# A change to a kernel

A Trainium2 kernel in raw Bass. Each change is traced through the code before it is run; then its result is given, and at the end why.

## The inputs

The reference program's inputs, by name, type and shape:

~~~text
x: float32 [6250, 256]
src: int32 [106250]
dst: int32 [106250]
edge_attr_256: float32 [106250, 256]
L0_gnn_W1: float32 [256, 512]
L0_gnn_b1: float32 [512]
L0_gnn_bn_gamma: float32 [512]
L0_gnn_bn_beta: float32 [512]
L0_gnn_W2: float32 [512, 256]
L0_gnn_b2: float32 [256]
L0_gnn_ln_w: float32 [256]
L0_gnn_ln_b: float32 [256]
L0_gnn_gn_w: float32 [256]
L0_gnn_gn_b: float32 [256]
L0_gnn_gn_ms: float32 [256]
L0_mix_W_qkv: float32 [256, 768]
L0_mix_b_qkv: float32 [768]
L0_mix_W_out: float32 [256, 256]
L0_mix_b_out: float32 [256]
L0_ffn_router_w: float32 [8, 256]
L0_ffn_w1: float32 [8, 682, 256]
L0_ffn_w2: float32 [8, 256, 682]
L0_ffn_w3: float32 [8, 682, 256]
~~~

## The kernel

This version passes the check below. Parts that the changes do not touch are left out, as marked.

~~~python
import math
from contextlib import ExitStack
import concourse.bass as bass
from concourse import mybir
F32 = mybir.dt.float32
F16 = mybir.dt.float16
I32 = mybir.dt.int32
ALU = mybir.AluOpType
ACT = mybir.ActivationFunctionType
AX = mybir.AxisListType
N = 6250
C = 256
E = 106250
CB = C // 128
TR = 125
# ... lines 16 to 20 left out
EB = 1024
EK = EB // 128
NB = -(-E // EB)
# ... lines 24 to 44 left out
NP = 128
PT = -(-N // NP)
LASTN = N - (PT - 1) * NP
MANY = 1024.0
ROW = C + 4
EPS = 1e-5
# ... lines 51 to 56 stand in the diff
    for part in (slice(0, SPLIT), slice(SPLIT, TR)):
        eng.dma_start(out[part], in_[part]).then_inc(sem, 16)
def moved(n, h):
    return (n - h) * (MOVED // 2)
class K:
    pass
def pairs(eng, n, body):
    for h in range(2):
        body(h, h)
    if n // 2 > 1:
        with eng.Fori(1, n // 2) as i:
# ... lines 68 to 71 left out
def first_two(n):
    return isinstance(n, int) and n < 2
def the_first(n):
    return isinstance(n, int) and n == 0
def build(nc, A, out):
    k = K()
    with ExitStack() as ctx:
        k.nc, k.A, k.out = nc, A, out
        k.sem = lambda name: ctx.enter_context(nc.semaphore(name))
        k.psum = [ctx.enter_context(nc.psum_tensor(f"bank{i}", [128, 512], F32)) for i in range(8)]
        def sb(name, shape, dt=F32, where=ctx):
            return where.enter_context(nc.sbuf_tensor(name, shape, dt))
        k.sb = sb
        k.xn_d = nc.dram_tensor("xn_rows", (N, C), F32, kind="Internal").ap()
# ... lines 86 to 90 left out
        k.ones = sb("ones", [128, 128])
# ... lines 92 to 99 left out
        with ExitStack() as big:
            k.UTn = sb("node_sum", [128, PT + 1, C], F32, big)
            k.UT = k.UTn[:, :, :].rearrange("p t c -> p (t c)")[:, 0:CB * N].rearrange("p (b n) -> p b n", b=CB)
            with ExitStack() as mid:
                k.XNT = sb("xnT", [128, PT, CB, NP], F32, mid)
# ... lines 105 to 125 left out
def tables(k, st):
    k.src = k.sb("src_table", [128, NB, EK], I32, st)
    k.dstl = k.sb("dst_in_window", [128, NB, EK], F32, st)
    k.dstp = k.sb("dst_partition", [128, NB, EK], F32, st)
    k.btile = k.sb("window_tile", [1, NB], I32, st)
    k.here = k.sb("in_first_tile", [128, NB], F32, st)
    k.next = k.sb("in_second_tile", [128, NB], F32, st)
# ... lines 133 to 139 stand in the diff
    k.iota = k.sb("iota_window", [128, WIN], F32, st)
    k.GA = [k.sb(f"gathered{h}", [128, EK, C], F32, st) for h in range(2)]
    k.g_in = [k.sem(f"gathered_in{h}") for h in range(2)]
    k.strays = k.sb("stray_count", [1, 1], I32, st)
# ... lines 144 to 153 stand in the diff
    NG = PT // G
    ON_ACT = 3
    NX_BUF = 3
    BANKS = 4
    STEPS = [(g, min(2, G - g)) for g in range(0, G, 2)]
    NS = len(STEPS)
    X = [sb(f"x_in{h}", [128, G, C], F32, st) for h in range(NX_BUF)]
# ... lines 161 to 171 left out
    outside = sb("outside_window", [128, NB, EK], F32, st)
    wrapped = sb("past_tile_end", [128, NB, EK], F32, st)
    rank = sb("partition_rank", [128, 1], F32, st)
    wqkv = sb("w_qkv", [128, CB, 3 * C], F32, st)
    bq_row = sb("b_qkv_rows", [128, 3 * C], F32, st)
    b_out_row = sb("b_out_rows", [128, C], F32, st)
    bv_col = sb("b_v", [128, CB], F32, st)
    bv_wide = sb("b_v_wide", [128, CB, 128], F32, st)
# ... lines 180 to 185 stand in the diff
    xn_st, blank, tr_full, tr_free = sem("xn_stored"), sem("node_sum_blank"), sem("tr_full"), sem("tr_free")
    tab_in, w_in = sem("tables_in"), sem("weights_in")
    tab_f, dst_turned, src_turned, base_ready, base_full, src_ready, dst_local, seen_out, dst_ready = (sem(n) for n in (
        "tables_as_floats", "dst_turned", "src_turned", "window_base_ready", "window_base_full", "src_table_ready",
        "dst_local_ready", "seen_masked", "dst_table_ready"))
# ... lines 191 to 193 left out
    valid = lambda n, g: rows_of(tile(n, g))
    with nc.Block() as block:
        @block.sync
        def _(sp):
            def load(n):
# ... lines 199 to 201 left out
                x, rows = X[n % NX_BUF], A["x"][n * G * NP:min(N, (n + 1) * G * NP), :]
                if n < NG - 1:
                    sp.dma_start(x[:, :, :], rows.rearrange("(g p) c -> p g c", g=G)).then_inc(x_in[n % NX_BUF], 16)
                else:
                    full = (G - 1) * NP
                    sp.dma_start(x[:, 0:G - 1, :], rows[0:full, :].rearrange("(g p) c -> p g c", g=G - 1)).then_inc(x_in[n % NX_BUF], 16)
                    sp.dma_start(x[0:LASTN, G - 1, :], rows[full:full + LASTN, :]).then_inc(x_in[n % NX_BUF], 16)
# ... lines 209 to 212 left out
            for to, name in ((dsti, "dst"), (srci, "src")):
# ... lines 214 to 219 left out
            sp.dma_start(k.wout[:, :, :], t("L0_mix_W_out").rearrange("(b p) n -> p b n", p=128)).then_inc(w_in, 16)
# ... lines 221 to 227 left out
        def _(act):
            act.wait_ge(k.consts, k.CONST)
            for n in range(NG):
# ... lines 231 to 240 left out
                for s, (g, w) in enumerate(STEPS):
# ... lines 242 to 244 left out
                    if v == NP:
                        act.activation(k.XNT[:, tile(n, g):tile(n, g) + w, :, :].rearrange("p t b n -> p (t b n)"),
                                       bank[m % BANKS][:, 0:w * C], ACT.Copy).then_inc(tr_free, 1)
                    else:
                        act.activation(k.XNT[:, tile(n, g), :, 0:v],
                                       bank[m % BANKS][:, 0:C].rearrange("p (b n) -> p b n", b=CB)[:, :, 0:v], ACT.Copy).then_inc(tr_free, 1)
        @block.gpsimd
        def _(pool):
            pool.memset(k.ident[:, :], 0.0)
            pool.memset(k.ones[:, :], 1.0).then_inc(k.consts, 1)
# ... lines 255 to 259 left out
            pool.memset(k.UTn[:, PT - 1:PT + 1, :], 0.0).then_inc(blank, 1)
# ... lines 261 to 263 left out
            def store(n):
                pool.wait_ge(xn_dve, n + 1)
                pool.wait_ge(xn_act, n + 1)
                rows, t = k.xn_d[n * G * NP:min(N, (n + 1) * G * NP), :], n * G
                if n < NG - 1:
                    pool.dma_start(rows.rearrange("(g p) c -> p g c", g=G), k.UTn[:, t:t + G, :]).then_inc(xn_st, 16)
                else:
                    full = (G - 1) * NP
                    pool.dma_start(rows[0:full, :].rearrange("(g p) c -> p g c", g=G - 1), k.UTn[:, t:t + G - 1, :]).then_inc(xn_st, 16)
                    pool.dma_start(rows[full:full + LASTN, :], k.UTn[0:LASTN, t + G - 1, :]).then_inc(xn_st, 16)
            for n in range(5):
                store(n)
            pool.wait_ge(dst_local, 1)
            pool.affine_select(out=k.dstl[:, NB - 1, :], in_=k.dstl[:, NB - 1, :], compare_op=ALU.is_ge, fill=0.5,
                               base=-SEEN, pattern=[[1, EK]], channel_multiplier=EK).then_inc(seen_out, 1)
            for n in range(5, NG):
# ... lines 280 to 286 stand in the diff
                h, x = n % 2, X[n % NX_BUF]
                dve.wait_ge(x_in[n % NX_BUF], 16 * (n // NX_BUF + 1) + (16 if n == NG - 1 else 0))
                for g in range(G):
                    dve.bn_stats(stats[h][:, g, :], x[:, g, :])
                dve.drain()
# ... lines 292 to 311 left out
            def bases():
# ... lines 313 to 319 left out
                dve.tensor_scalar(k.btile[:, :], basei[0:1, 0, :], NP.bit_length() - 1, None, ALU.arith_shift_right)
                dve.tensor_scalar(basei[0:1, 1, :], basei[0:1, 0, :], NP - 1, None, ALU.bitwise_and)
# ... lines 322 to 324 left out
                for j in range(2):
                    dve.tensor_copy(k.src[:, :, 4 * j:4 * j + 4].rearrange("p b k -> p k b"),
                                    bank[6 + j][:, 0:4 * NB].rearrange("p (k b) -> p k b", k=4)).then_inc(src_ready, 1)
            def centred():
# ... lines 329 to 333 left out
                for b in range(CB):
                    last = dve.tensor_scalar(bv_wide[:, b, :], k.ones[:, :], bv_col[:, b:b + 1], None, ALU.mult)
# ... lines 336 to 339 left out
                for b in range(CB):
                    dve.tensor_scalar(k.wqv[:, b, 0:C], wqkv[:, b, 0:C], msum[:, 0, b:b + 1], None, ALU.subtract)
                    dve.tensor_scalar(k.wk[:, b, :], wqkv[:, b, C:2 * C], msum[:, 1, b:b + 1], None, ALU.subtract)
                dve.tensor_scalar(k.brow[:, 0:C], bq_row[0:1, 0:C], msum[0:1, 0, CB:CB + 1], None, ALU.subtract)
                dve.tensor_scalar(k.bk[:, :], bq_row[:, C:2 * C], msum[:, 1, CB:CB + 1], None, ALU.subtract)
            def locals_():
                dve.wait_ge(base_full, 1)
                first = lambda j: bank[4][:, j * NB:(j + 1) * NB]
                dve.tensor_tensor(k.dstl[:, :, :], k.dstl[:, :, :], first(0).unsqueeze(2).to_broadcast([128, NB, EK]), ALU.subtract).then_inc(dst_local, 1)
                dve.tensor_scalar(k.here[:, :], first(1), rank[:, :], None, ALU.is_le)
                dve.tensor_scalar(k.next[:, :], first(1), rank[:, :], None, ALU.is_gt)
# ... lines 351 to 353 left out
                dve.tensor_tensor(k.dstp[:, :, :], k.dstl[:, :, :], first(1).unsqueeze(2).to_broadcast([128, NB, EK]), ALU.add)
# ... lines 355 to 358 left out
                dve.tensor_scalar(wrapped[:, :, :], k.dstp[:, :, :], float(NP), float(-NP), ALU.is_ge, ALU.mult)
# ... lines 360 to 367 left out
            def products():
# ... lines 369 to 371 left out
                dve.tensor_copy(k.wqv[:, :, C:2 * C], both)
                dve.tensor_copy(k.bvo[:, :], bank[7][:, 0:C])
                dve.tensor_tensor(k.brow[:, C:2 * C], bank[7][0:1, 0:C], b_out_row[0:1, :], ALU.add)
                dve.drain()
                for b in range(CB):
                    d = k.wqv[:, b, C + b * 128:C + (b + 1) * 128]
                    dve.tensor_tensor(d, d, k.ident[:, :], ALU.add)
            for n, work in enumerate((None, table_floats, bases, centred, turned_weights, locals_, products)):
                norm(n)
                if work:
                    work()
        @block.tensor
        def _(pe):
            pe.wait_ge(k.consts, k.CONST)
            def turn(n):
                pe.wait_ge(xn_dve, n + 1)
                pe.wait_ge(xn_act, n + 1)
                for s, (g, w) in enumerate(STEPS):
                    m = n * NS + s
                    if m >= BANKS:
                        pe.wait_ge(tr_free, m - BANKS + 1)
                    for i in range(w):
                        v = valid(n, g + i)
                        for b in range(CB):
                            last = pe.transpose(bank[m % BANKS][:, i * C + b * NP:i * C + b * NP + v],
                                                k.UTn[0:v, tile(n, g + i), b * 128:(b + 1) * 128], k.ident[0:v, 0:v])
                    last.then_inc(tr_full, 1)
            def table_turns():
                for rows, at, done, count in ((dstf, 4, dst_turned, 1), (srcf, 6, src_turned, 2)):
                    pe.wait_ge(tab_f, count)
                    for e in range(EK):
                        last = pe.transpose(bank[at + e // 4][:, (e % 4) * NB:(e % 4 + 1) * NB],
                                            rows[:, :].rearrange("b (p k) -> b k p", k=EK)[:, e, :], k.ident[0:NB, 0:NB])
                    last.then_inc(done, 1)
            def base_rows():
                pe.wait_ge(base_ready, 1)
                for j in range(2):
                    last = pe.matmul(bank[4][:, j * NB:(j + 1) * NB], k.ones[0:1, :], basef[0:1, j, :], start=True, stop=True)
# ... lines 410 to 418 left out
            def weight_products():
                pe.wait_ge(wv_copied, 2)
                pe.wait_ge(bv_ready, 1)
                for b in range(CB):
                    for c in range(CB):
                        pe.matmul(bank[6][:, b * C:(b + 1) * C], wvT[:, c, b * 128:(b + 1) * 128], k.wout[:, c, :],
                                  start=c == 0, stop=c == CB - 1)
                for c in range(CB):
                    last = pe.matmul(bank[7][:, 0:C], bv_wide[:, c, :], k.wout[:, c, :], start=c == 0, stop=c == CB - 1)
                last.then_inc(wvo_full, 1)
            for n, work in enumerate((None, table_turns, base_rows, None, weight_products, None, None)):
                turn(n)
                if work:
                    work()
# ... lines 433 to 440 stand in the diff
    K2 = [sb(f"key_squared{h}", [128, C], F32, st) for h in three]
    KS = [sb(f"key_sum{h}", [128, 1], F32, st) for h in three]
# ... lines 443 to 456 stand in the diff
    knorm = sb("key_norms", [128, CB], F32, st)
    KW = sb("kv_out_weights", [128, CB, C], F32, st)
    WINP, KP, MP, NRM = k.psum[0:2], k.psum[2:4], k.psum[4:6], k.psum[6]
    QV, QTP, TP = k.psum[2:5], k.psum[5], k.psum[6:8]
    STRAY = k.psum[7]
    ea_in = [sem(f"edge_attr_in{h}") for h in three]
    xt_in = [sem(f"rows_in_{h}") for h in two]
    r_out = [sem(f"residual_out{h}") for h in two]
    added, relu_done, win_full, evac = (sem(n) for n in (
        "edges_added", "relu_done", "window_full", "window_added"))
    kp_full, kb_done, k2_done, rs_done, k4_done, kv_used = (sem(n) for n in (
        "key_psum_full", "key_done", "key_squared_done", "row_scaled_done", "key_fourth_done", "key_rows_used"))
    kx_copied, kx_turned, kxt_copied, norm_std, kw_full, kw_ready = (sem(n) for n in (
        "key_by_node_copied", "key_by_node_turned", "key_by_nodeT_copied", "key_norm_std", "kv_out_full", "kv_out_ready"))
# ... lines 471 to 480 stand in the diff
    def second_pass(b):
        t = b - P2
        return t if 0 <= t < PT else None
    def is_tile(t):
        return 0 <= t < PT
    with nc.Block() as block:
        @block.sync
        def _(sp):
            def load(b):
# ... lines 490 to 492 left out
                sp.dma_start(EA[b % 3][:, :, :], A["edge_attr_256"][lo:lo + EB, :].rearrange("(p k) c -> p k c", k=EK)).then_inc(ea_in[b % 3], 16)
            def rows(t, again):
                v, n = rows_of(t), t + (PT if again else 0)
                if n >= 2:
                    if n - 2 < PT:
                        sp.wait_ge(rs_done, n - 1)
                    else:
                        sp.wait_ge(r_done, n - 2 - PT + 1)
                src = A["x"] if again else k.xn_d
                sp.dma_start(XT[n % 2][0:v, :], src[t * NP:t * NP + v, :]).then_inc(xt_in[n % 2], 16)
            def store(t):
                v = rows_of(t)
                sp.wait_ge(r_done, t + 1)
                sp.dma_start(k.r_d[t * NP:t * NP + v, :], RT[t % 2][0:v, :]).then_inc(r_out[t % 2], 16)
            load(0)
            load(1)
            for b in range(NB):
                if b + 2 < NB:
                    load(b + 2)
                if is_tile(b - P1):
                    rows(b - P1, False)
                if is_tile(b - P2):
                    rows(b - P2, True)
                if is_tile(b - P2 - 2):
                    store(b - P2 - 2)
            for t in range(NB - P2 - 2, PT):
                store(t)
            sp.wait_ge(r_out[0], 16 * ((PT + 1) // 2))
            sp.wait_ge(r_out[1], 16 * (PT // 2))
# ... lines 522 to 540 stand in the diff
                    if b + 1 < NB:
                        select(b + 1, e)
                    last = dve.tensor_tensor(ea[:, e, :], ga[:, e, :], ea[:, e, :], ALU.add)
                last.then_inc(added, 1)
            def into_tiles(b):
                dve.wait_ge(win_full, b + 1)
                if b > 0:
                    dve.wait_ge(evac, b)
                at = dve.value_load(k.btile[0:1, b:b + 1], min_val=0, max_val=PT - 1)
                for j, here in enumerate((k.here, k.next)):
                    u = k.UTn[:, bass.ds(at + j, 1), :].rearrange("p a c -> p (a c)")
                    last = dve.scalar_tensor_tensor(u, WINP[b % 2][:, 0:C], here[:, b:b + 1], u, ALU.mult, ALU.add)
                last.then_inc(evac, 1)
            def key(t):
                v, h = rows_of(t), t % 2
                dve.wait_ge(kp_full, t + 1)
                if t >= 2:
                    dve.wait_ge(k2_done, t - 1)
                dve.tensor_tensor(KB[h][0:v, :], KP[h][0:v, 0:C], k.bk[0:v, :], ALU.add).then_inc(kb_done, 1)
            def scaled(t):
                v, h = rows_of(t), t % 2
# ... lines 562 to 566 left out
                dve.reciprocal(VS[h][0:v, C:C + 1], KT[0:v, :])
                dve.drain()
                dve.wait_ge(xt_in[h], 16 * (t // 2 + 1))
                dve.tensor_scalar(VS[h][0:v, 0:C], XT[h][0:v, :], VS[h][0:v, C:C + 1], None, ALU.mult).then_inc(rs_done, 1)
            def finish_keys():
                dve.wait_ge(stray_full, 1)
                dve.tensor_copy(k.strays[:, :], STRAY[0:1, 0:1]).then_inc(stray_out, 1)
                dve.wait_ge(kv_used, PT)
                for q in range(CB):
                    dve.tensor_copy(KX[:, q, :], MP[q][:, 0:C + 1])
                dve.tensor_copy(nrow[:, :], NRM[0:1, 0:C]).then_inc(kx_copied, 1)
                dve.wait_ge(kx_turned, 1)
                dve.tensor_copy(KXT[:, :, :], KP[0][:, :].rearrange("p (b c) -> p b c", b=CB)).then_inc(kxt_copied, 1)
# ... lines 580 to 586 left out
                for q in range(CB):
                    dve.scalar_tensor_tensor(KW[:, q, :], k.bvo[:, :], KX[:, q, C:C + 1], KP[1][:, q * C:(q + 1) * C], ALU.mult, ALU.add)
# ... lines 589 to 592 left out
            def residual(t):
                v, h = rows_of(t), t % 2
                n = t + PT
# ... lines 596 to 607 left out
                if t >= 2:
                    dve.wait_ge(r_out[h], 16 * (t // 2))
                dve.scalar_tensor_tensor(RT[h][0:v, :], TP[h][0:v, 0:C], QD[h][0:v, :], XT[n % 2][0:v, :], ALU.mult, ALU.add)
                dve.drain()
                dve.tensor_tensor(RT[h][0:v, :], RT[h][0:v, :], QV[t % 3][0:v, C:2 * C], ALU.add).then_inc(r_done, 1)
            for e in range(EK):
# ... lines 614 to 621 stand in the diff
                    key(b - P1)
                if is_tile(b - P1 - 1):
# ... lines 624 to 630 stand in the diff
        def _(act):
            def relu(b):
                act.wait_ge(added, b + 1)
                act.activation(EA[b % 3][:, :, :], EA[b % 3][:, :, :], ACT.Relu).then_inc(relu_done, 1)
            def squared(t):
                v = rows_of(t)
# ... lines 637 to 639 left out
                act.activation(K2[t % 3][0:v, :], KB[t % 2][0:v, :], ACT.Square, accum_out=KS[t % 3][0:v, :]).then_inc(k2_done, 1)
            def fourth(t):
                v, h = rows_of(t), t % 2
# ... lines 643 to 646 left out
                act.activation(K4[h][0:v, :], K2[t % 3][0:v, :], ACT.Square, scale=VS[h][0:v, C:C + 1]).then_inc(k4_done, 1)
            def query(t):
                v, h = rows_of(t), t % 2
                act.wait_ge(qv_full, t + 1)
# ... lines 651 to 653 left out
                act.activation(Q2[h][0:v, :], QV[t % 3][0:v, 0:C], ACT.Square, accum_out=QS[0:v, t:t + 1]).then_inc(q2_done, 1)
            def query_fourth(t):
                v, h = rows_of(t), t % 2
# ... lines 657 to 659 left out
                act.activation(Q4[0:v, :], Q2[h][0:v, :], ACT.Square, accum_out=QF[0:v, t:t + 1]).then_inc(q4_done, 1)
            def query_turned(t):
                v, h = rows_of(t), t % 2
                act.wait_ge(qt_full, t + 1)
                if t >= 2:
                    act.wait_ge(t_full, t - 1)
                act.activation(Q2T[h][:, :, 0:v], QTP[:, 0:C].rearrange("p (b n) -> p b n", b=CB)[:, :, 0:v], ACT.Copy).then_inc(q2t_done, 1)
            def query_norm(t):
# ... lines 668 to 679 stand in the diff
                if is_tile(b - P1):
                    squared(b - P1)
                if is_tile(b - P1 - 1):
                    fourth(b - P1 - 1)
                if b == FIN:
                    act.wait_ge(kx_turned, 1)
                    act.activation(knorm[:, :], NRM[:, C:C + CB], ACT.Sqrt).then_inc(norm_std, 1)
            for t in range(NB - P2 - 1, PT):
                query_fourth(t)
                query_turned(t)
                query_norm(t)
# ... lines 691 to 712 stand in the diff
                pe.wait_ge(kx_copied, 1)
                pe.wait_ge(kb_done, PT)
                for q in range(CB):
                    for c in range(CB):
                        pe.transpose(KP[0][:, c * C + q * 128:c * C + (q + 1) * 128], KX[:, q, c * 128:(c + 1) * 128], k.ident[:, :])
                for q in range(CB):
                    last = pe.matmul(NRM[:, C + q:C + q + 1], nrow[0:1, q * 128:(q + 1) * 128], k.ones[0:1, 0:1], start=True, stop=True,
                                     skip_group_check=True)
                last.then_inc(kx_turned, 1)
                pe.wait_ge(kxt_copied, 1)
                for q in range(CB):
                    for c in range(CB):
# ... lines 725 to 770 stand in the diff
    GA = sb("stray_gathered", [128, EK, C], F32, st)
    MSG = sb("stray_message", [128, EK, C], F32, st)
    SEL = sb("stray_select", [128, EK, NP], F32, st)
    IDX = sb("stray_src", [128, EK], I32, st)
    dsti = sb("stray_dst_table", [128, NB, EK], I32, st)
    dst = sb("stray_dst", [128, NB, EK], F32, st)
    outside = sb("stray_outside", [128, NB, EK], F32, st)
    local = sb("stray_dst_in_tile", [128, EK], F32, st)
    dst_in, ea_in, g_in, idx_ready = (sem(n) for n in ("stray_dst_in", "stray_edge_attr_in", "stray_gathered_in", "stray_index_ready"))
    begun, sel_done, sums_full = (sem(n) for n in ("stray_gathers_begun", "stray_select_done", "stray_sums_full"))
    SUM = k.psum[0]
    def batches(eng, body):
        with eng.Fori(0, NB - 1) as b:
            body(b, b * EB)
        body(NB - 1, LAST)
    with nc.Block() as block:
        @block.sync
        def _(sp):
            there_are = sp.value_load(k.strays[0:1, 0:1], min_val=0, max_val=E)
            with sp.If(there_are > 0):
                sp.dma_start(dsti[:, 0:NB - 1, :], A["dst"][0:(NB - 1) * EB].rearrange("(b p k) -> p b k", p=128, k=EK)).then_inc(dst_in, 16)
                sp.dma_start(dsti[:, NB - 1, :], A["dst"][LAST:E].rearrange("(p k) -> p k", k=EK)).then_inc(dst_in, 16)
                def load(b, lo):
                    sp.wait_ge(idx_ready, b + 1)
                    sp.dma_start(EA[:, :, :], A["edge_attr_256"][bass.ds(lo, EB), :].rearrange("(p k) c -> p k c", k=EK)).then_inc(ea_in, 16)
                batches(sp, load)
        @block.gpsimd
        def _(pool):
            there_are = pool.value_load(k.strays[0:1, 0:1], min_val=0, max_val=E)
            with pool.If(there_are > 0):
                def gather(b, lo):
                    pool.wait_ge(idx_ready, b + 1)
                    pool.sem_inc(begun, 1)
                    for e in range(EK):
                        pool.indirect_dma_start(
                            out=GA[:, e, :], out_offset=None, in_=k.xn_d[:, :],
                            in_offset=bass.IndirectOffsetOnAxis(ap=IDX[:, e:e + 1], axis=0)).then_inc(g_in, 16)
                batches(pool, gather)
        @block.vector
        def _(dve):
            there_are = dve.value_load(k.strays[0:1, 0:1], min_val=0, max_val=E)
            with dve.If(there_are > 0):
# ... lines 813 to 824 left out
                def batch(b, lo):
                    dve.tensor_copy(IDX[:, :], k.src[:, bass.ds(b, 1), :].rearrange("p a k -> p (a k)")).then_inc(idx_ready, 1)
                    dve.tensor_copy(local[:, :], dst[:, bass.ds(b, 1), :].rearrange("p a k -> p (a k)"))
                    dve.wait_ge(ea_in, b * 16 + 16)
                    dve.wait_ge(g_in, b * (16 * EK) + 16 * EK)
                    dve.tensor_tensor(MSG[:, :, :], GA[:, :, :], EA[:, :, :], ALU.add)
# ... lines 831 to 833 left out
                    with dve.Fori(0, PT) as t:
                        for e in range(EK):
                            last = dve.tensor_scalar(SEL[:, e, :], k.iota[:, 0:NP], local[:, e:e + 1], None, ALU.is_equal)
                        last.then_inc(sel_done, 1)
                        dve.drain()
                        dve.tensor_scalar(local[:, :], local[:, :], float(NP), None, ALU.subtract)
                        dve.wait_ge(sums_full, b * PT + t + 1)
                        w = k.UTn[:, bass.ds(t, 1), :].rearrange("p a c -> p (a c)")
# ... lines 842 to 845 left out
        def _(pe):
            there_are = pe.value_load(k.strays[0:1, 0:1], min_val=0, max_val=E)
            with pe.If(there_are > 0):
                def batch(b, lo):
                    with pe.Fori(0, PT) as t:
                        pe.wait_ge(sel_done, b * PT + t + 1)
                        for e in range(EK):
                            last = pe.matmul(SUM[:, 0:C], SEL[:, e, :], MSG[:, e, :], start=e == 0, stop=e == EK - 1)
                        last.then_inc(sums_full, 1)
                batches(pe, batch)
def gnn_mlp_stage(k, st):
    nc, sb, sem, A = k.nc, k.sb, k.sem, k.A
    UP = 2 * NP
# ... lines 859 to 880 left out
    TP = k.psum[6:8]
# ... lines 882 to 897 left out
    with nc.Block() as block:
# ... lines 899 to 931 left out
        def _(pe):
            pe.wait_ge(w_in, 32)
            def turn(c, h):
                if c > 1:
                    pe.wait_ge(ut_done, c - 1)
                for b in range(CB):
                    for j in range(-(-width(c) // NP)):
                        last = pe.transpose(TP[h][:, b * UP + j * NP:b * UP + (j + 1) * NP],
                                            k.UTn[:, 2 * c + j, b * 128:(b + 1) * 128], k.ident[:, :])
                last.then_inc(ut_full, 1)
# ... lines 942 to 951 left out
            turn(0, 0)
            for c in range(NU):
                if c + 1 < NU:
                    turn(c + 1, 1 - c % 2)
# ... lines 956 to 965 left out
            for n, w in ((0, 2), (1, 2)):
                pe.wait_ge(gsum_in, n + 1)
                pe.matmul(GP[:, n * 2:n * 2 + w], k.ones[:, :], tmp[:, n, 0:w], start=True, stop=True).then_inc(gsum_out, 1)
        @block.scalar
        def _(act):
            act.wait_ge(col_in, 16 * 9)
            def weight_high(n):
# ... lines 973 to 976 left out
                act.activation(PARTS[m][:, 0, :], RAW[m][:, :], ACT.Copy, scale=SW).then_inc(wt_hi, 1)
# ... lines 978 to 989 left out
            def activate(c, h):
                if not first_two(c):
# ... lines 992 to 1120 left out
def residual_stage(k, st):
    nc, sb, sem = k.nc, k.sb, k.sem
    G = 5
    NG = NT // G
    two = range(2)
    Z = [sb(f"activatedT{h}", [128, G, CB, TR], F32, st) for h in two]
    R = [sb(f"residual_in{h}", [TR, G, C], F32, st) for h in two]
    XN = [sb(f"tokens{h}", [TR, G, C], F32, st) for h in two]
    XT = [sb(f"tokensT{h}", [128, G, CB, TR], F32, st) for h in two]
# ... lines 1130 to 1132 left out
    r_in = [sem(f"residual_rows_in{h}") for h in two]
    x1_out, tok_out = [sem(f"x1_out{h}") for h in two], [sem(f"token_rows_out{h}") for h in two]
# ... lines 1135 to 1140 left out
    with nc.Block() as block:
        @block.sync
        def _(sp):
            def move(n, h):
                rows = bass.ds(n * (G * TR), G * TR)
                if not first_two(n):
                    sp.wait_ge(x1_out[h], moved(n, h))
                    sp.wait_ge(tok_out[h], moved(n, h))
                move_rows(sp, R[h][:, :, :], k.r_d[rows, :].rearrange("(g p) c -> p g c", g=G), r_in[h])
            pairs(sp, NG, move)
        @block.gpsimd
        def _(pool):
            def store(n, h):
                rows = bass.ds(n * (G * TR), G * TR)
                pool.wait_ge(x1_done, n + 1)
                pool.sem_inc(k.pool_turn, 1)
                move_rows(pool, k.acc_d[rows, :].rearrange("(g p) c -> p g c", g=G), R[h][:, :, :], x1_out[h])
                pool.wait_ge(xn_done, n + 1)
                pool.sem_inc(k.pool_turn, 1)
                move_rows(pool, k.tok_d[rows, 0:C].rearrange("(g p) c -> p g c", g=G), XN[h][:, :, :], tok_out[h])
            pairs(pool, NG, store)
            for h in two:
# ... lines 1163 to 1165 left out
        def _(act):
            def activate(n, h):
                for g in range(G):
                    for b in range(CB):
                        last = act.activation(Z[h][:, g, b, :], k.UT[:, b, bass.ds(n * (G * TR) + g * TR, TR)], ACT.Relu,
                                              scale=k.gsc[:, b:b + 1], bias=k.gbi[:, b:b + 1])
                last.then_inc(z_done, 1)
            def logits(n):
                act.wait_ge(lg_full, n + 1)
                act.activation(k.LG[:, bass.ds(n * G, G), :], LP[0:TR, 0:G * NX].rearrange("p (g e) -> p g e", g=G),
                               ACT.Copy).then_inc(lg_done, 1)
            def rest(n, h, more):
# ... lines 1178 to 1182 left out
                for g in range(G):
                    act.wait_ge(xt_full, n * G + g + 1)
                    act.activation(XT[h][:, g, :, :], XP[g % 2][:, 0:CB * TR].rearrange("p (b n) -> p b n", b=CB),
                                   ACT.Copy).then_inc(xt_free, 1)
                if not the_first(n):
# ... lines 1188 to 1194 left out
            with act.Fori(1, NG // 2 - 1) as i:
                for h in two:
# ... lines 1197 to 1201 left out
        def _(pe):
            def turn(n, h):
                pe.wait_ge(z_done, n + 1)
                if not the_first(n):
                    pe.wait_ge(x1_done, n)
                for g in range(G):
                    for b in range(CB):
                        last = pe.transpose(zp(g)[:, b * 128:(b + 1) * 128], Z[h][:, g, b, :], k.ident[:, :])
                last.then_inc(zt_full, 1)
# ... lines 1211 to 1217 left out
            def rest(n, h, more):
                if more:
                    turn(n + 1, 1 - h)
                if not the_first(n):
# ... lines 1222 to 1229 left out
            turn(0, 0)
            rest(0, 0, True)
            rest(1, 1, True)
            with pe.Fori(1, NG // 2 - 1) as i:
                for h in two:
# ... lines 1235 to 1239 left out
        def _(dve):
            def norm(n, h):
# ... lines 1242 to 1259 left out
                if not first_two(n):
# ... lines 1261 to 1278 left out
def dispatch_stage(k, st, W, te, tef, used):
    nc, sb, sem, A = k.nc, k.sb, k.sem, k.A
    two = range(2)
    GP = 5
    NG = NT * 2 // GP
    LANE = [sb(f"slot_lane_select{h}", [TR, GP, 128], F32, st) for h in two]
    COL = [sb(f"slot_column_token{h}", [TR, GP, SLOTS], F32, st) for h in two]
# ... lines 1286 to 1289 left out
    run = [T(f"running{h}", [128, NT, NX]) for h in two]
    cnt = [T(f"expert_ends{h}", [128, NX]) for h in two]
# ... lines 1292 to 1303 left out
    with nc.Block() as block:
# ... lines 1305 to 1331 left out
        def _(pe):
# ... lines 1333 to 1336 left out
            pe.matmul(k.psum[7][:, 0:NT * NX], k.ones[0:TR, :], flat, start=True, stop=True).then_inc(ranks, 1)
# ... lines 1338 to 1463 left out
def expert_stage(k, st, W, te, tef, used, lo, hi):
    nc, NTILES = k.nc, hi - lo
    sb = lambda name, *a: k.sb(f"{name}_{lo}", *a)
    sem = lambda name: k.sem(f"{name}_{lo}")
    two = range(2)
# ... lines 1469 to 1471 left out
    XG = [sb(f"rows{h}", [128, TB, ROW], F32, st) for h in two]
    X16 = [sb(f"rowsT_parts{h}", [128, 2, CB, TT], F16, st) for h in two]
    SIL = [sb(f"silu{s}", [128, 512], F32, st) for s in two]
    GF = [sb(f"gated{s}", [128, 512], F32, st) for s in two]
    G16 = [sb(f"gated_parts{h}", [128, 2, HB * TT], F16, st) for h in two]
    YS = [sb(f"expert_out{h}", [128, TB, C], F32, st) for h in two]
    gate = sb("row_gates", [128, NTILES + 1, TB], F32, st)
    gd = sb("gate_terms", [128, 2, TB], F32, st)
    xg_in = [sem(f"rows_in{h}") for h in two]
    xt_full, x_hi, x_done = sem("rowsT_full"), sem("rowsT_high"), sem("rowsT_done")
    h_full, silu_done, g_done, g_hi, g_lo = (sem(n) for n in ("hidden_step_full", "silu_done", "gated_done", "gated_high", "gated_low"))
    y_full, y_done, added, landed, pe_turn, act_turn, g_blank = (sem(n) for n in (
# ... lines 1484 to 1489 left out
    def tiles(eng, body):
        body(0, 0, False, False)
        body(1, 1, False, True)
        if NTILES // 2 > 1:
            with eng.Fori(1, NTILES // 2) as i:
                for h in two:
# ... lines 1496 to 1498 left out
    def w(e, part, lo, n):
        return W[:, bass.ds(e, 1), part:part + 1, lo:lo + n].rearrange("q a b n -> q (a b n)")
# ... lines 1501 to 1504 left out
    with nc.Block() as block:
        @block.sync
        def _(sp):
            with reached(sp):
                sp.wait_ge(added, 16 * TB * NTILES)
        @block.gpsimd
        def _(pool):
            with reached(pool):
                for h in two:
                    pool.memset(G16[h][:, :, (HB - 1) * TT:HB * TT], 0.0).then_inc(g_blank, 1)
                def gather(i):
                    pool.wait_ge(x_done, i + 1)
                    for t in range(TB):
                        at = (lo + i) * TB + t
                        pool.indirect_dma_start(out=XG[i % 2][:, t, :], out_offset=None, in_=k.tok_d[:, :],
                                                in_offset=bass.IndirectOffsetOnAxis(ap=k.row_of[:, at:at + 1], axis=0)).then_inc(xg_in[i % 2], 16)
                def add(i):
                    pool.wait_ge(y_done, i + 3)
                    if i > 0:
                        pool.wait_ge(added, i * (16 * TB))
                    pool.sem_inc(landed, 1)
                    for t in range(TB):
                        at = (lo + i) * TB + t
                        pool.indirect_dma_start(out=k.acc_d[:, :], out_offset=bass.IndirectOffsetOnAxis(ap=k.sum_of[:, at:at + 1], axis=0),
                                                in_=YS[i % 2][:, t, :], in_offset=None, compute_op=ALU.add).then_inc(added, 16)
                for i in range(3):
                    gather(i)
                for i in range(NTILES + 2):
                    if i >= 2:
                        add(i - 2)
                    if i + 3 <= NTILES:
                        gather(i + 3)
        @block.tensor
        def _(pe):
            with reached(pe):
                def turn(i, h):
                    pe.wait_ge(xg_in[h], (i - h) * (8 * TB) + 16 * TB)
                    pe.wait_ge(x_done, i + 2)
                    for b in range(CB):
                        for t in range(TB):
                            last = pe.transpose(XP[:, b * TT + t * 128:b * TT + (t + 1) * 128], XG[h][:, t, b * 128:(b + 1) * 128], k.ident[:, :])
                    last.then_inc(xt_full, 1)
# ... lines 1547 to 1577 left out
                expert_of = lambda i: pe.value_load(te[0:1, bass.ds(i + lo, 1)], min_val=0, max_val=NX - 1)
                turn(0, 0)
                def tile(i, h, _, before):
                    e = expert_of(i)
                    eb = expert_of(i - 1) if before else None
                    for s in range(SN):
                        hidden(i, h, s, e)
                        if s == 0:
                            turn(i + 1, 1 - h)
# ... lines 1587 to 1591 left out
        def _(act):
            with reached(act):
                def rows_high(i, h):
                    act.wait_ge(xt_full, i + 1)
                    act.activation(X16[h][:, 0, :, :], XP[:, :].rearrange("p (b n) -> p b n", b=CB), ACT.Copy, scale=SX).then_inc(x_hi, 1)
                def step(i, h, s):
# ... lines 1598 to 1603 left out
                    for at, cols, tail in halves(s):
                        last = act.activation(G16[h][at, 0, s * 512 + cols.start:s * 512 + cols.stop], GF[r][at, cols], ACT.Copy)
                    last.then_inc(g_hi, 1)
                def out(i, h):
# ... lines 1608 to 1610 left out
                    for t in range(TB):
                        act.activation(YS[h][:, t, :], YP[h][:, t * C:(t + 1) * C], ACT.Copy,
                                       scale=gate[:, bass.ds(i, 1), t:t + 1].rearrange("p a t -> p (a t)"))
# ... lines 1614 to 1702 left out
~~~

## The check

Each version is built for the chip and then run in the instruction-level simulator with its race detector on. The run must end, and the outputs must be finite and agree with the reference within bounds. A version can fail by a data race, a semaphore race, a deadlock, NaN or inf, wrong values, a read of memory that it has not written, or a refusal by the build. The simulator fills memory that was never written with NaN and refuses most reads of bytes that still belong to an earlier tile.

## Change 1, to the kernel above

~~~diff
--- before.py
+++ after.py
@@ -51,6 +51,7 @@
 EPS_DIV = 1e-7
 EPS_NORM = 1e-12
 SX, SW, SG = 64.0, 256.0, 16.0
+AHEAD = 3
 SPLIT = TR // 16 * 16
 MOVED = 32
 def move_rows(eng, out, in_, sem):
@@ -133,7 +134,6 @@
     k.wk = k.sb("w_k", [128, CB, C], F32, st)
     k.wqv = k.sb("w_q_and_v_out", [128, CB, 2 * C], F32, st)
     k.wvo = k.sb("w_v_out", [128, CB, C], F32, st)
-    k.wout = k.sb("w_out", [128, CB, C], F32, st)
     k.bk = k.sb("b_k_rows", [128, C], F32, st)
     k.bvo = k.sb("b_v_out_rows", [128, C], F32, st)
     k.brow = k.sb("b_q_and_out_row", [1, 2 * C], F32, st)
@@ -144,10 +144,10 @@
     k.stray_col = k.sb("stray_counts", [128, 1], F32, st)
 def rows_of(t):
     return min(NP, N - t * NP)
-def gather(k, pool, b, h):
+def gather(k, pool, b, rows, done):
     for e in range(EK):
-        pool.indirect_dma_start(out=k.GA[h][:, e, :], out_offset=None, in_=k.xn_d[:, :],
-                                in_offset=bass.IndirectOffsetOnAxis(ap=k.src[:, b, e:e + 1], axis=0)).then_inc(k.g_in[h], 16)
+        pool.indirect_dma_start(out=rows[:, e, :], out_offset=None, in_=k.xn_d[:, :],
+                                in_offset=bass.IndirectOffsetOnAxis(ap=k.src[:, b, e:e + 1], axis=0)).then_inc(done, 16)
 def layernorm_stage(k, st):
     nc, sb, sem, A = k.nc, k.sb, k.sem, k.A
     G = 7
@@ -180,6 +180,7 @@
     wvT = sb("w_vT", [128, CB, C], F32, st)
     msum = sb("mean_sums", [128, 2, CB + 1], F32, st)
     rw = sb("router_w", [NX, C], F32, st)
+    k.wout = sb("w_out", [128, CB, C], F32, st)
     x_in = [sem(f"x_in_{h}") for h in range(NX_BUF)]
     var_done, std_done, scale_done, xn_dve, xn_act = (sem(n) for n in (
         "ln_var_done", "ln_std_done", "ln_scale_done", "xn_done_vector", "xn_done_scalar"))
@@ -280,7 +281,7 @@
                 store(n)
             pool.wait_ge(src_ready, 2)
             pool.wait_ge(xn_st, 16 * (NG + 1))
-            gather(k, pool, 0, 0)
+            gather(k, pool, 0, k.GA[0], k.g_in[0])
         @block.vector
         def _(dve):
             def norm(n):
@@ -433,8 +434,10 @@
 def edge_mix_stage(k, st):
     nc, sb, sem, A = k.nc, k.sb, k.sem, k.A
     two, three = range(2), range(3)
+    LATER = 2
     EA = [sb(f"edge_attr{h}", [128, EK, C], F32, st) for h in three]
-    GA, g_in = k.GA, k.g_in
+    GA = [*k.GA, sb("gathered2", [128, EK, C], F32, st)]
+    g_in = [*k.g_in, sem("gathered_in2")]
     SEL = [sb(f"dst_select{h}", [128, EK, NP], F32, st) for h in three]
     XT = [sb(f"rows_in{h}", [128, C], F32, st) for h in two]
     KB = [sb(f"key{h}", [128, C], F32, st) for h in two]
@@ -443,14 +446,14 @@
     KT = sb("key_sum_shifted", [128, 1], F32, st)
     VS = [sb(f"row_scaled{h}", [128, C + 1], F32, st) for h in two]
     K4 = [sb(f"key_fourth{h}", [128, C], F32, st) for h in two]
-    Q2 = [sb(f"query_squared{h}", [128, C], F32, st) for h in two]
-    Q4 = sb("query_fourth", [128, C], F32, st)
-    Q2T = [sb(f"query_squaredT{h}", [128, CB, NP], F32, st) for h in two]
+    Q2, Q4 = K2[0:2], K2[2]
+    Q2T = [K4[h][:, :].rearrange("p (b n) -> p b n", b=CB) for h in two]
     QS = sb("query_sums", [128, PT], F32, st)
     QF = sb("query_fourth_sums", [128, PT], F32, st)
     QN = sb("query_norms", [128, PT], F32, st)
     QD = [sb(f"query_scale{h}", [128, 1], F32, st) for h in two]
-    RT = [sb(f"residual_tile{h}", [128, C], F32, st) for h in two]
+    RT = KB
+    XS = [sb(f"node_rowsT{h}", [128, CB, NP], F32, st) for h in two]
     KX = sb("key_by_node", [128, CB, C + 1], F32, st)
     KXT = sb("key_by_nodeT", [128, CB, C], F32, st)
     nrow = sb("key_norm_row", [1, C], F32, st)
@@ -471,10 +474,14 @@
     qv_full, q2_done, q4_done, qn_done, qt_full, q2t_done, t_full, r_done = (sem(n) for n in (
         "query_value_full", "query_squared_done", "query_fourth_done", "query_norm_done", "queryT_full", "queryT_done",
         "mix_full", "residual_done"))
+    xs_done = sem("node_rowsT_copied")
     stray_full, stray_out = sem("strays_summed"), sem("strays_copied")
-    RUN = 2
     P1, P2 = 1, PT + 5
     FIN = PT + 3
+    SIX = 6
+    KEY_END = (P1 + PT - 1) // SIX * SIX
+    ASK_BEGIN = -(-(P2 + 3) // SIX) * SIX
+    ASK_END = (P2 + PT - 1) // SIX * SIX
     def first_pass(b):
         t = b - P1
         return t if 0 <= t < PT else None
@@ -522,19 +529,17 @@
         @block.gpsimd
         def _(pool):
             for b in range(1, NB):
-                if b % RUN == 0:
-                    pool.wait_ge(g_in[(b - 1) % 2], 16 * EK * ((b - 1) // 2 + 1))
-                if b >= 2:
-                    pool.wait_ge(added, b - 1)
-                gather(k, pool, b, b % 2)
+                if b >= AHEAD:
+                    pool.wait_ge(added, b - AHEAD + 1)
+                gather(k, pool, b, GA[b % AHEAD], g_in[b % AHEAD])
         @block.vector
         def _(dve):
             def select(b, e):
                 dve.tensor_scalar(SEL[b % 3][:, e, :], k.iota[:, :], k.dstp[:, b, e:e + 1], None, ALU.is_equal)
             def add(b):
-                ea, ga = EA[b % 3], GA[b % 2]
+                ea, ga = EA[b % 3], GA[b % AHEAD]
                 dve.wait_ge(ea_in[b % 3], 16 * (b // 3 + 1))
-                dve.wait_ge(g_in[b % 2], 16 * EK * (b // 2 + 1))
+                dve.wait_ge(g_in[b % AHEAD], 16 * EK * (b // AHEAD + 1))
                 if b > 1:
                     dve.wait_ge(win_full, b - 1)
                 for e in range(EK):
@@ -614,8 +619,8 @@
                 select(0, e)
             for b in range(NB):
                 add(b)
-                if b > 0:
-                    into_tiles(b - 1)
+                if b >= LATER:
+                    into_tiles(b - LATER)
                 if is_tile(b - P2 - 2):
                     residual(b - P2 - 2)
                 if is_tile(b - P1):
@@ -624,7 +629,8 @@
                     scaled(b - P1 - 1)
                 if b == FIN:
                     finish_keys()
-            into_tiles(NB - 1)
+            for b in range(NB - LATER, NB):
+                into_tiles(b)
             for t in range(NB - P2 - 2, PT):
                 residual(t)
         @block.scalar
@@ -668,12 +674,23 @@
                 v = rows_of(t)
                 act.wait_ge(q4_done, t + 1)
                 act.activation(QN[0:v, t:t + 1], QF[0:v, t:t + 1], ACT.Sqrt).then_inc(qn_done, 1)
+            def rowsT(n):
+                if n >= 2:
+                    if n - 2 < PT:
+                        act.wait_ge(kp_full, n - 1)
+                    else:
+                        act.wait_ge(qv_full, n - 1 - PT)
+                v = rows_of(n % PT)
+                act.activation(XS[n % 2][:, :, 0:v], k.XNT[:, n % PT, :, 0:v], ACT.Copy).then_inc(xs_done, 1)
             for b in range(NB):
+                relu(b)
+                if is_tile(b + 1 - P1):
+                    rowsT(b + 1 - P1)
+                if is_tile(b + 1 - P2):
+                    rowsT(b + 1 - P2 + PT)
                 if is_tile(b - P2 - 1):
                     query_fourth(b - P2 - 1)
                     query_turned(b - P2 - 1)
-                relu(b)
-                if is_tile(b - P2 - 1):
                     query_norm(b - P2 - 1)
                 if is_tile(b - P2):
                     query(b - P2)
@@ -691,22 +708,24 @@
         @block.tensor
         def _(pe):
             pe.matmul(STRAY[0:1, 0:1], k.stray_col[:, :], k.ones[:, 0:1], start=True, stop=True).then_inc(stray_full, 1)
-            def scatter(b):
+            def scatter(b, j):
+                if not first_two(b):
+                    pe.wait_ge(evac, b - LATER + 1)
                 pe.wait_ge(relu_done, b + 1)
                 for e in range(EK):
-                    last = pe.matmul(WINP[b % 2][:, 0:C], SEL[b % 3][:, e, :], EA[b % 3][:, e, :], start=e == 0, stop=e == EK - 1)
+                    last = pe.matmul(WINP[j % 2][:, 0:C], SEL[j % 3][:, e, :], EA[j % 3][:, e, :], start=e == 0, stop=e == EK - 1)
                 last.then_inc(win_full, 1)
-            def keys(t):
-                v, h = rows_of(t), t % 2
+            def keys(t, j, v):
+                h = j % 2
+                pe.wait_ge(xs_done, t + 1)
                 for c in range(CB):
-                    last = pe.matmul(KP[h][0:v, 0:C], k.XNT[:, t, c, 0:v], k.wk[:, c, :], start=c == 0, stop=c == CB - 1)
+                    last = pe.matmul(KP[h][0:v, 0:C], XS[h][:, c, 0:v], k.wk[:, c, :], start=c == 0, stop=c == CB - 1)
                 last.then_inc(kp_full, 1)
-            def key_sums(t):
-                v, h = rows_of(t), t % 2
+            def key_sums(t, j, v, first, done):
+                h = j % 2
                 pe.wait_ge(k4_done, t + 1)
-                first, done = t == 0, t == PT - 1
                 for q in range(CB):
-                    pe.matmul(MP[q][:, 0:C + 1], K2[t % 3][0:v, q * 128:(q + 1) * 128], VS[h][0:v, :],
+                    pe.matmul(MP[q][:, 0:C + 1], K2[j % 3][0:v, q * 128:(q + 1) * 128], VS[h][0:v, :],
                               start=first, stop=done, skip_group_check=True)
                 pe.matmul(NRM[0:1, 0:C], k.ones[0:v, 0:1], K4[h][0:v, :], start=first, stop=done, skip_group_check=True).then_inc(kv_used, 1)
             def key_weights():
@@ -725,46 +744,61 @@
                         last = pe.matmul(KP[1][:, q * C:(q + 1) * C], KXT[:, c, q * 128:(q + 1) * 128], k.wvo[:, c, :],
                                          start=c == 0, stop=c == CB - 1)
                 last.then_inc(kw_full, 1)
-            def query_value(t):
-                v = rows_of(t)
-                if t == 0:
+            def query_value(t, j, v):
+                if the_first(t):
                     pe.wait_ge(kw_ready, 1)
-                if t >= 3:
+                if not (isinstance(t, int) and t < 3):
                     pe.wait_ge(r_done, t - 2)
+                pe.wait_ge(xs_done, t + PT + 1)
                 for c in range(CB):
-                    pe.matmul(QV[t % 3][0:v, :], k.XNT[:, t, c, 0:v], k.wqv[:, c, :], start=c == 0, stop=False)
-                pe.matmul(QV[t % 3][0:v, :], k.ones[0:1, 0:v], k.brow[0:1, :], start=False, stop=True).then_inc(qv_full, 1)
-            def query_turns(t):
-                v, h = rows_of(t), t % 2
+                    pe.matmul(QV[j % 3][0:v, :], XS[(j + PT) % 2][:, c, 0:v], k.wqv[:, c, :], start=c == 0, stop=False)
+                pe.matmul(QV[j % 3][0:v, :], k.ones[0:1, 0:v], k.brow[0:1, :], start=False, stop=True).then_inc(qv_full, 1)
+            def query_turns(t, j, v):
+                h = j % 2
                 pe.wait_ge(q2_done, t + 1)
                 for c in range(CB):
                     last = pe.transpose(QTP[:, c * NP:c * NP + v], Q2[h][0:v, c * 128:(c + 1) * 128], k.ident[0:v, 0:v])
                 last.then_inc(qt_full, 1)
-            def mixed(t):
-                v, h = rows_of(t), t % 2
+            def mixed(t, j, v):
+                h = j % 2
                 pe.wait_ge(q2t_done, t + 1)
-                if t == 0:
+                if the_first(t):
                     pe.wait_ge(stray_out, 1)
                 for c in range(CB):
                     last = pe.matmul(TP[h][0:v, 0:C], Q2T[h][:, c, 0:v], KW[:, c, :], start=c == 0, stop=c == CB - 1)
                 last.then_inc(t_full, 1)
-            for b in range(NB):
-                if is_tile(b - P1):
-                    keys(b - P1)
-                if is_tile(b - P1 - 2):
-                    key_sums(b - P1 - 2)
-                if is_tile(b - P2):
-                    query_value(b - P2)
-                if is_tile(b - P2 - 1):
-                    query_turns(b - P2 - 1)
+            def turn(b):
+                for t, work in ((b - P1, keys), (b - P1 - 2, key_sums), (b - P2, query_value), (b - P2 - 1, query_turns)):
+                    if is_tile(t):
+                        work(t, t, rows_of(t), *((t == 0, t == PT - 1) if work == key_sums else ()))
                 if b == FIN:
                     key_weights()
-                scatter(b)
-                if is_tile(b - P2 - 1):
-                    mixed(b - P2 - 1)
+                scatter(b, b)
+                t = b - P2 - 1
+                if is_tile(t):
+                    mixed(t, t, rows_of(t))
+            for b in range(SIX):
+                turn(b)
+            with pe.Fori(1, KEY_END // SIX) as i:
+                for j in range(SIX):
+                    b = i * SIX + j
+                    keys(b - P1, j - P1, NP)
+                    key_sums(b - P1 - 2, j - P1 - 2, NP, False, False)
+                    scatter(b, j)
+            for b in range(KEY_END, ASK_BEGIN):
+                turn(b)
+            with pe.Fori(ASK_BEGIN // SIX, ASK_END // SIX) as i:
+                for j in range(SIX):
+                    b = i * SIX + j
+                    query_value(b - P2, j - P2, NP)
+                    query_turns(b - P2 - 1, j - P2 - 1, NP)
+                    scatter(b, j)
+                    mixed(b - P2 - 1, j - P2 - 1, NP)
+            for b in range(ASK_END, NB):
+                turn(b)
             for t in range(NB - P2 - 1, PT):
-                query_turns(t)
-                mixed(t)
+                query_turns(t, t, rows_of(t))
+                mixed(t, t, rows_of(t))
 def stray_stage(k, st):
     nc, sb, sem, A = k.nc, k.sb, k.sem, k.A
     EA = sb("stray_edge_attr", [128, EK, C], F32, st)
~~~

### Trace

1. Hunks in order.
 - `AHEAD = 3` is a new constant.
 - `k.wout` leaves `tables` and is allocated in `layernorm_stage`.
 - `gather` takes its buffer and semaphore as arguments, and the layernorm call passes `k.GA[0], k.g_in[0]`.
 - `GA` and `g_in` gain a third entry.
 - `Q2, Q4` become `K2`, `Q2T` becomes views of `K4`, `RT` becomes `KB`. `XS` and `xs_done` are new.
 - The pool drops its `g_in` wait and uses three slots.
 - `into_tiles` lags by `LATER = 2`, with an `evac` wait in `scatter`.
 - Scalar gains `rowsT`, and `relu` moves to the front of each trip.
 - The tensor queue rolls two ranges into `Fori` loops, with `j` for slots.

2. Constants. PT = 49, LASTN = 106, NB = 104, P1 = 1, P2 = 54, FIN = 52. KEY_END = 49//6*6 = 48, ASK_BEGIN = 60, ASK_END = 102//6*6 = 102. `Fori` excludes its end, as `batches` shows with `Fori(0, NB - 1)` followed by `body(NB - 1, LAST)`. The key loop therefore runs b = 6..47 and the ask loop b = 60..101.

3. Do the rolled loops drop or add work? At b = 6..47, keys t is 5..46 and key_sums t is 3..44, all full tiles, none first or last. b = 48..59 is unrolled and holds keys 47 and 48, key_sums 45..48, `key_weights` at 52 and query_value 0..5. At b = 60..101, query_value is 6..47, turns and mixed 5..46. b = 102 has query_value(48) with 106 rows; b = 103 has turns and mixed of 48. The closing range(49, 49) is empty. Every tile occurs once.

4. Do slots by `j` agree with the unrolled ones? b = 6i + j, and 6 is divisible by 2 and 3, so `SEL[j % 3]`, `WINP[j % 2]` and `K2[(j - 3) % 3]` match; negative j works modulo. For t = b - 54, `XS[(j + PT) % 2]` with j - 54 gives the parity of t + 49, the writer's n. `QV[j % 3]` keeps its class because 6 divides by 3. Loop expressions are not int, so `first_two` and `the_first` are False and the `evac` and `r_done` waits are emitted.

5. Window banks. `scatter(b)` waits `evac >= b - 1`, which means into_tiles 0..b-2 are done, and into_tiles(b-2) is the reader of `WINP[b % 2]`. At b = 2 it needs evac 1; at b = 103 it needs 102, supplied by into_tiles(101) in vector trip 103. The tail does 102 and 103. Vector reads one bank while the tensor engine writes the other, so no bank collision.

6. Is there a wait cycle? add(b) needs win_full b-1, i.e. scatter(b-2), which needs into_tiles(b-4). Vector finished that in trip b-2. into_tiles(b-2) needs the same scatter. scatter(b) needs relu(b), hence add(b), and into_tiles(b-2), both ahead of anything in vector trip b that waits for that trip's tensor work. No cycle there.

7. Selection slots: add(b) writes `SEL[(b+1) % 3]`, last read by scatter(b-2), and waits `win_full, b - 1` first. That holds with the longer lag.

8. Gather slots. gather(0) fills `GA[0]` in the earlier block; b = 1, 2 fill slots 1 and 2 without a wait, as first uses. gather(3) waits added 1, so add(0) has read slot 0 and already waited g_in[0] at 128. b = 102 uses slot 0 and waits added 100, i.e. add(99). Expected values 128*(b//3 + 1) are right for three slots, and each slot semaphore has only one batch in flight. With the `g_in` wait gone, up to 24 indirect DMAs can be queued instead of about 16. The Trainium skill (Debugging Trainium Hangs) warns that too many descriptors for the Pool carveout hang. At 128 rows each, 24*128 = 3072 pairs; rings of 16 KiB on 16 partitions hold 16384 16-byte entries, so the printed figures leave room.

9. `rowsT` against its readers. At scalar trip b it makes n = b for b = 0..48; keys(b-1) at tensor trip b waits xs_done b. n = 2 waits kp_full 1, keys(0) having read `XS[0]`. n = 49 (b = 53) waits kp_full 48, n = 50 waits 49, covering keys(47) and keys(48). n = 51 waits qv_full 1, query_value(0), the reader of `XS[1]`. query_value(t) waits t + 50, exactly the increment of n = t + 49. Last tile: 106 columns copied and 106 read. keys(b-2) lies in tensor trip b-1, whose needs were met before scalar trip b, so no cycle.

10. KP reuse: keys(t) writes the bank key(t-2) read. scatter(t) precedes it and needs add(t), which vector issues after key(t-2); xs_done t+1 also follows relu(t). Ordered.

11. Moved `relu`. query_turned(b-55) needs qt_full from `query_turns`, which tensor trip b issues before scatter(b). mixed follows scatter(b) and waits q2t_done. `TP[h]`: mixed(t) at trip t+55 follows scatter(t+55), hence add(t+55), after residual(t-2) in vector trip t+54. QTP: the next turns follow mixed(t-1), which waited q2t_done t. Both orders survive.

12. Aliases. Can query(0) overwrite `K2` while key sums read it? It waits qv_full 1; query_value(0) follows key_sums(48) in the tensor queue, and the Trainium skill (TensorE) says matmuls complete in program order. `Q4` and `K4` as `Q2T` come later on that chain. `RT` as `KB`: scalar squared(48) reads KB[0]; k2_done leads to fourth(48), k4_done 49, key_sums(48), qv_full and finally the t_full chain before residual(0). `K4` viewed as [128, 2, 128] covers its 256 columns. Store reads `RT` under r_done, and reuse waits r_out.

13. FIN. finish_keys needs kv_used 49 from tensor trip 51; kx_turned comes from trip 52 before scatter(52), and relu(52) needs only add(52), already issued. kw_ready is waited at t = 0 in trip 54. It closes.

14. `k.wout` is allocated before the layernorm block, loaded there and read in `weight_products`. `key_weights` uses `k.wvo`. No printed later read remains.

15. Space, bytes per partition in the edge stage. node_sum 51200 + xnT 50176 = 101376. Tables: 9984 + 1248 + 12288 + 512 (WIN taken as 128, SEL's width) + 16384 + small = about 40480. Edge: EA 24576, GA 8192, SEL 12288, XT 2048, KB 2048, K2 3072, VS 2056, K4 2048, sums 588, XS 2048, KX 2056, KXT 2048, nrow 1024, KW 2048, small, about 66250. With ident and ones 1024 the total is about 209130 of about 212,800. Net growth is +1024. Constants at lines 86 to 99 are left out, so some 3.7 KB remain for them; no printed line exceeds the limit. The layernorm total is unchanged.

16. Weighing: no ordering fault is found. Remaining doubts are the hidden constants' space and the deeper gather queue. The riskiest new access is the tensor engine's overwrite of `WINP[j % 2]`, closed by `pe.wait_ge(evac, b - LATER + 1)`. The forecast is a pass.

Verdict before the run: it passes the check (chance of passing: 79 in 100).

### Result

The version passed the check. It also gave the right result on a Trainium2 chip.

## Why change 1 passed

A near version read memory that it had not written, or went out of bounds:

~~~text
RuntimeError: Attempt to read data for sbuf tensor xnT (id: 14) accessed memory that's partially uninitialized
~~~

From that version to this one:

~~~diff
--- before.py
+++ after.py
@@ -681,5 +681,6 @@
                     else:
                         act.wait_ge(qv_full, n - 1 - PT)
-                act.activation(XS[n % 2][:, :, :], k.XNT[:, n % PT, :, :], ACT.Copy).then_inc(xs_done, 1)
+                v = rows_of(n % PT)
+                act.activation(XS[n % 2][:, :, 0:v], k.XNT[:, n % PT, :, 0:v], ACT.Copy).then_inc(xs_done, 1)
             for b in range(NB):
                 relu(b)
~~~

The place that could most easily have broken is the copy added to the scalar queue, `rowsT`, at the last tile. `rows_of(48)` is 6250 - 6144 = 106, and the layernorm block writes that tile only through `k.XNT[:, tile(n, g), :, 0:v]`, so columns 106 to 127 of both blocks of `xnT` have no writer in the printed code. The line `v = rows_of(n % PT)` with `0:v` on both operands of the activation keeps the copy inside the written columns. It does so twice: at n = 48 (trip 48) and at n = 97 (trip 101).

The near version differs only there. It copied `k.XNT[:, n % PT, :, :]`, and its message names `xnT` as "partially uninitialized", which fits tile 48; n = 48 is the likely first trip, since the message gives no trip.

The rule, that a copy such as this activation may read only written bytes, is the check's own. `keys` and `query_value` read only `0:v` of `XS`, so the extra columns would probably not have changed a chip result; that was not run.

Reuse of the two `XS` slots is kept by `act.wait_ge(kp_full, n - 1)` and `act.wait_ge(qv_full, n - 1 - PT)`.

The trace in hindsight. The forecast was right. Step 9 decided the place at risk with "106 columns copied and 106 read". It matched the copy to its readers but did not name the writer of `xnT`, which also stops at 106; step 16 put the risk on `WINP` instead.

Steps 8 and 15 held open doubts. The pass and the chip result settle that the queue of 24 gathers (3 batches of 8) and the space suffice here; the recounted edge-stage total is about 209 KB of about 212,800 bytes, with a net growth of 10240 - 9216 = 1024.

Step 15 rested on left-out lines for the constants and on a WIN inferred from the width of `SEL`; step 12 on unseen waits in `residual` and `fourth`, while the `qv_full` wait it used in `query` is printed; step 8 on a ring size worked out from the skill's figures, not measured.

To carry over. When a change adds a copy of a buffer whose last tile is short, compare the columns copied with the columns the earlier stage wrote, as well as with the columns the later reader uses.
